# A change to a kernel

A Trainium2 kernel in raw Bass. Each change is traced through the code before it is run; then its result is given, and at the end why.

## The inputs

From the reference program:

~~~python
kernel_name = 'mk_gnn_resnorm_d2_gnn_r32_9b8321'
~~~

The reference program's inputs, by name, type and shape:

~~~text
x: float32 [3125, 128]
src: int32 [103125]
dst: int32 [103125]
edge_type_8: int32 [103125]
edge_weight: float32 [103125]
L0_gnn_conv_w: float32 [3, 128, 128]
L0_gnn_conv_b: float32 [3, 128]
L0_gnn_lin_w: float32 [128, 512]
L0_gnn_lin_b: float32 [128]
L1_gnn_bases: float32 [4, 128, 128]
L1_gnn_w_comp: float32 [8, 4]
~~~

## The kernel

This version passes the check below. Parts that the changes do not touch are left out, as marked.

~~~python
import concourse.bass as bass
from concourse import mybir
from contextlib import ExitStack
def build_program(nc, x, src, dst, etype, eweight, conv_w, conv_b, lin_w, lin_b, bases, w_comp, out):
    fp32, bf16 = mybir.dt.float32, mybir.dt.bfloat16
    i32, u32 = mybir.dt.int32, mybir.dt.uint32
    ALU = mybir.AluOpType
    ACT = mybir.ActivationFunctionType
    AX = mybir.AxisListType
    ds = bass.ds
    P = 128
    N, D = x.shape
    E = src.shape[0]
    LAYERS = conv_w.shape[0]
    RELS, NB = w_comp.shape
    BLK = 125
    NBLK = N // BLK
    ROWL = E // BLK
    TILES = -(-E // P)
    TPB = 33
    BT = 3
# ... lines 22 to 30 stand in the diff
    PAIRS = DH * DN // 2
    DC = TS + TS % 2
    EC = DC + PAIRS
# ... lines 34 to 40 stand in the diff
    QW = BW * NBLK
    WIN = 256
# ... lines 43 to 46 left out
    NSMP = E // SSTEP // BLK
    GRP = 4
    GN = GRP * BW
    NGRP = -(-(N // BW) // GRP)
    CH = 480
# ... lines 52 to 54 left out
    CW = [CH] * (NCH - 1) + [N - CH * (NCH - 1)]
# ... lines 56 to 60 left out
    WN = 48
    WBACK = 21
    LO = [P * j // TPB - WBACK for j in range(TPB)]
# ... lines 64 to 69 left out
    with ctx:
# ... lines 71 to 74 left out
        ps = ctx.enter_context(nc.psum_tensor("ps", [P, 8, 512], fp32))
        arena = sb("arena", [P, ADJ], bf16)
        hT = sb("hT", [P, N], fp32)
        dinv_all = sb("dinv_all", [P, N], fp32)
# ... lines 79 to 83 left out
        ident = sb("ident", [P, P], fp32)
# ... lines 85 to 96 left out
        def carve(byte, cols, dt, size):
            return arena[:, byte // 2:(byte + cols * size) // 2].bitcast(dt)
# ... lines 99 to 131 left out
        wposf = sb("wposf", [P, PG], fp32)
        wpos = sb("wpos", [P, PG], u32)
# ... lines 134 to 137 left out
                for a in range(2)] for s in range(SLOTS // 2)]
# ... lines 139 to 162 stand in the diff
        aggf = carve(120640, NB * P, fp32, 4).rearrange("p (b n) -> p b n", b=NB)
        aggD = carve(122688, NB * DN, fp32, 4).rearrange("p (b n) -> p b n", b=NB)
# ... lines 165 to 170 left out
        idxg = carve(124448, TPB, u32, 4)
        iota_w = carve(124608, CODES, fp32, 4)
        iota_l = carve(145280, BLK, fp32, 4)
        ystage = carve(125312, 2 * D, fp32, 4).rearrange("p (s d) -> p s d", s=2)
        ystageD = carve(126336, 2 * D, fp32, 4).rearrange("p (s d) -> p s d", s=2)
        gat = carve(127360, TPB * D, fp32, 4).rearrange("p (j d) -> p j d", j=TPB)
# ... lines 177 to 183 stand in the diff
        H4 = 12544
        g_h = [carve(H4 * l, N, fp32, 4) for l in range(LAYERS)]
        g_hs = carve(H4 * 3, N, fp32, 4)
        g_iota = carve(H4 * 4, N, fp32, 4)
        g_hot = carve(H4 * 5, N, fp32, 4)
        G0 = H4 * 6
        g_dst, g_src, g_w, g_ty = [carve(G0 + 3328 * a, TILES, dt, 4) for a, dt in enumerate((fp32, u32, fp32, fp32))]
# ... lines 191 to 250 left out
        s_back = [sem(f"reloaded{r}") for r in range(6)]
# ... lines 252 to 258 left out
        s_x1r = sem("x1_rows_loaded")
# ... lines 260 to 267 left out
        s_wjob = sem("node_windows_transposed")
        s_wev = sem("node_windows_copied")
        s_rel = sem("coefficients_of_layer_done")
        s_abs = sem("distances_ready")
        s_ho = sem("source_onehots_ready")
        s_md = sem("dense_moving_ready")
        s_sb = sem("quad_built")
        s_se = sem("quad_copied")
        s_dp = sem("dense_product_done")
        s_da = sem("dense_sum_copied")
        s_df = sem("dense_transformed")
        s_dv = sem("dense_variance")
        s_dsq = sem("dense_std")
        s_dy = sem("dense_normalised")
        s_dout = sem("dense_stored")
# ... lines 283 to 291 left out
        s_fv = sem("chunk_variance")
        s_fs = sem("chunk_std")
        s_y = sem("chunk_normalised")
        s_out = sem("chunk_stored")
# ... lines 296 to 325 left out
        def cover(j):
            need = min(N, (j + 1) * UBT * BLK)
# ... lines 328 to 333 stand in the diff
        GC = UBT * BLK
        GW = [min(N, GC * (c + 1)) - GC * c for c in range(NUB)]
        PASSES = 1 + LAYERS + NB
        def general_sp(sp):
# ... lines 338 to 342 left out
            sp.dma_start(g_bases[:, :, :], bases.rearrange("b i o -> i b o")).then_inc(e_ld, 16)
            sp.dma_start(g_linb[:, :], lin_b.rearrange("(o d) -> o d", o=1).broadcast_to([P, D])).then_inc(e_ld, 16)
# ... lines 345 to 353 left out
        def general_pool(pool):
            pool.wait_ge(s_x1d, 16 * NUB)
            nc.gpsimd.iota(g_iota[:, :], pattern=[[1, N]], base=0, channel_multiplier=0, allow_small_or_imprecise_dtypes=True).then_inc(e_io, 1)
# ... lines 357 to 371 left out
        def general_act(act):
            act.wait_ge(e_mm, TILES + 1)
            for c in range(NUB):
                ins = nc.scalar.activation(dinv_all[:, GC * c:GC * c + GW[c]], ps[:, c, 0:GW[c]], ACT.Sqrt, bias=onesf[:, 0:1])
# ... lines 376 to 395 left out
            def onehots(p):
                with dve.Fori(0, TILES) as t:
                    dve.wait_ge(e_mm, t + ((TILES + 1) * p + 1))
                    if p > 0:
                        V.tensor_copy(g_idx1[:, 0:1], g_src[:, ds(t, 1)]).then_inc(e_idx, 1)
                    if p <= LAYERS:
                        V.tensor_scalar(g_hot[:, :], g_iota[:, :], g_dst[:, ds(t, 1)], None, ALU.is_equal).then_inc(e_hot, 1)
                    else:
                        co = g_coef[:, ds(t, 1), p - 1 - LAYERS]
                        V.tensor_scalar(g_hot[:, :], g_iota[:, :], g_dst[:, ds(t, 1)], co, ALU.is_equal, ALU.mult).then_inc(e_hot, 1)
                dve.wait_ge(e_mm, (TILES + 1) * (p + 1))
# ... lines 407 to 463 left out
        def general_pe(pe):
# ... lines 465 to 508 left out
            for b in range(NB):
# ... lines 510 to 514 left out
                for j in range(NUB):
                    pe.wait_ge(e_lc, NUB * (1 + b) + j)
                    for q, s in enumerate(blocks_of(j)):
                        last = T.matmul(ps[0:BLK, 7, D * q:D * (q + 1)], g_hs[:, BLK * s:BLK * (s + 1)], g_bases[:, b, :], start=True, stop=True)
                    last.then_inc(e_lin, 1)
        @block.sync
        def _(sp):
# ... lines 522 to 532 left out
            sp.dma_start(compB[:, :], w_comp.rearrange("(o r) b -> o (r b)", o=1).broadcast_to([P, RELS * NB])).then_inc(s_wl, 16)
# ... lines 534 to 542 left out
            with nc.allow_non_contiguous_dma(reason="a column per row block"):
                sp.dma_start(dinv_col[0:BLK, :], dinv_d[0:N].rearrange("(s p) -> p s", p=BLK)).then_inc(s_dinvl, 16)
            sp.dma_start(dinv_all[:, :], dinv_d[0:N].rearrange("(o n) -> o n", o=1).broadcast_to([P, N])).then_inc(s_dinva, 16)
# ... lines 546 to 553 left out
            sp.dma_start(h_old[0], hT[:, :]).then_inc(s_hs, 16)
            A0 = NCH * (LAYERS - 1)
# ... lines 556 to 572 stand in the diff
                sp.dma_start(x1_d[b0 * BLK:b1 * BLK, :].rearrange("(s p) d -> p s d", p=BLK), xb[0:BLK, b0:b1, :]).then_inc(s_x1d, 16)
            FULL = P * (NCHK - 1)
            out_v = out[0:FULL, :].rearrange("(s p) d -> s p d", p=P)
            sp.wait_ge(s_flag, 1)
            covered = sp.value_load(flag[0:1, 0:1], min_val=0, max_val=1)
            with sp.If(covered == 1):
                sp.wait_ge(s_x1d, 16 * NUB)
# ... lines 580 to 595 stand in the diff
                sp.wait_ge(s_dout, 16 * DH)
# ... lines 597 to 674 left out
        def _(act):
# ... lines 676 to 695 left out
            for a in range(2):
                for q in range(3):
# ... lines 698 to 700 left out
                    for bb in range(nb):
                        ins = nc.scalar.copy(o[:, bb, :, :], ps[:, n % 7, 256 * bb:256 * bb + 256].rearrange("p (h g) -> p h g", h=2))
# ... lines 703 to 711 left out
            def write_block(c, i, slot):
# ... lines 713 to 715 left out
                at = i * (2 * GN) + slot * GN
                nc.scalar.copy(region[:, :, at:at + GN], ps[:, 3 + k % SLOTS, 0:GN * NBLK].rearrange("p (n s) -> p s n", s=NBLK), saturate=False).then_inc(s_ach, 1)
                counts = ps[:, 3 + k % SLOTS, 0:GN * NBLK]
                nc.scalar.activation(above[k % SLOTS], counts, ACT.Relu, bias=minus7[:, 0:1], accum_out=over[:, k:k + 1]).then_inc(s_adj, 1)
            def parts(l, t):
                if t < NUB:
                    b0, nb = blocks_of(t)[0], len(blocks_of(t))
                    act.wait_ge(s_uf, NUB * l + t + 1)
                    nc.scalar.copy(u[0:BLK, b0:b0 + nb, 0, :], work[0:BLK, t % 3, 0:nb * D].rearrange("p (s d) -> p s d", d=D)).then_inc(s_hi, 1)
                if 0 < t <= NUB:
                    b0, nb = blocks_of(t - 1)[0], len(blocks_of(t - 1))
                    act.wait_ge(s_r1, NUB * l + t)
                    nc.scalar.copy(u[0:BLK, b0:b0 + nb, 1, :], work[0:BLK, (t - 1) % 3, 0:nb * D].rearrange("p (s d) -> p s d", d=D)).then_inc(s_mid, 1)
# ... lines 729 to 747 left out
            for l in range(1, LAYERS):
                for t in range(NUB + 1):
                    parts(l, t)
# ... lines 751 to 757 stand in the diff
                if j < NUB:
                    b0, nb = blocks_of(j)[0], len(blocks_of(j))
                    act.wait_ge(s_var, j + 1)
                    nc.scalar.activation(rstd[0:BLK, b0:b0 + nb], mv[0:BLK, b0:b0 + nb, 1], ACT.Sqrt, bias=epst[0:BLK, 0:1]).then_inc(s_std, 1)
                if j > 0:
                    b0, nb = blocks_of(j - 1)[0], len(blocks_of(j - 1))
                    act.wait_ge(s_shift, j)
                    for q in range(b0, b0 + nb):
                        ins = nc.scalar.activation(xb[0:BLK, q, :], xb[0:BLK, q, :], ACT.Identity, bias=shift[0:BLK, q:q + 1], scale=rstd[0:BLK, q:q + 1])
                        ins.then_inc(s_x1, 1) if q == b0 + nb - 1 else ins.then_inc(s_ach, 1)
            act.wait_ge(s_flag, 1)
            covered = act.value_load(flag[0:1, 0:1], min_val=0, max_val=1)
            with act.If(covered == 1):
                act.wait_ge(s_zero, 4)
# ... lines 772 to 790 stand in the diff
                        else:
                            ins.then_inc(s_ach, 1)
                def root(c):
                    act.wait_ge(s_fv, c + 1)
                    nc.scalar.activation(fst[:, 8:9], fst[:, 7:8], ACT.Sqrt, bias=epst[:, 0:1]).then_inc(s_fs, 1)
                def root_dense(h):
                    act.wait_ge(s_dv, h + 1)
                    nc.scalar.activation(fstD[0:DN, 8:9], fstD[0:DN, 7:8], ACT.Sqrt, bias=epst[0:DN, 0:1]).then_inc(s_dsq, 1)
# ... lines 799 to 828 stand in the diff
                root_dense(DH - 1)
                root(NCHK - 1)
# ... lines 831 to 833 left out
        def _(dve):
            chain = [0]
            def link(ins):
                chain[0] = chain[0] + 1
                ins.then_inc(s_vch, 1)
                dve.wait_ge(s_vch, chain[0])
            def rolled(lo, hi, links, body):
                start = chain[0]
                with dve.Fori(lo, hi) as i:
                    chain[0] = (i - lo) * links + start
                    body(i)
                chain[0] = start + links * (hi - lo)
# ... lines 846 to 907 left out
            def onehots(k, pair, first, groups=2):
                if not first:
                    dve.wait_ge(s_blk, k - (SLOTS - 2))
                for a in range(2):
                    w = (P, QW)[a]
                    codes = sT[a][:, ds(k * 8, 8 * groups)].rearrange("p (j t) -> p j t", t=2)
                    V.tensor_tensor(hot[pair][a][:, 0:GRP * groups, 0:w, :], iota_v[:, None, 0:w, :].broadcast_to([P, GRP * groups, w, 2]),
                                    codes[:, :, None, :].broadcast_to([P, GRP * groups, w, 2]), ALU.is_equal).then_inc(s_hot, 1)
            def scaled(l, t):
# ... lines 917 to 920 left out
                bank = BANK0[t] if l == 0 else 5 + t % 3
# ... lines 922 to 941 left out
            def post(l, c):
                w, at = CW[c], CH * c
# ... lines 944 to 947 left out
                V.tensor_tensor(z, ps[:, agg_bank(l, c), 0:w], dinv_all[:, at:at + w], ALU.mult).then_inc(s_rd, 1)
                dve.wait_ge(s_rd, 2 * NCH * l + 2 * c + 1)
                V.tensor_scalar(m, z, b, 0.0, ALU.add, ALU.min).then_inc(s_rd, 1)
                dve.wait_ge(s_rd, 2 * NCH * l + 2 * c + 2)
                link(V.tensor_scalar(z, z, b, 0.0, ALU.add, ALU.max))
                link(V.tensor_tensor(h, h, z, ALU.add))
                dve.wait_ge(s_exp, NCH * l + c + 1)
# ... lines 955 to 967 stand in the diff
                        ins = V.scalar_tensor_tensor(cb, relw, s, cb, ALU.mult, ALU.add)
                    if r == RELS - 1 and b == NB - 1:
                        ins.then_inc(s_rel, 1)
                        dve.wait_ge(s_rel, 2 if dense else 1)
                    else:
                        link(ins)
            def windows():
                dve.wait_ge(s_wev, 4)
                dve.wait_ge(s_nid, 1)
                link(V.tensor_tensor(dstD[:, :], dstD[:, :], nodeD[:, :], ALU.subtract))
                link(V.tensor_scalar(insD[:, :], dstD[:, :], 0.0, None, ALU.is_ge))
                link(V.scalar_tensor_tensor(insD[:, :], dstD[:, :], 2.0, insD[:, :], ALU.is_lt, ALU.mult, accum_out=totals[:, 3:4]))
                link(V.tensor_tensor(wE[:, DC:EC], wE[:, DC:EC], insD[:, :], ALU.mult))
                link(V.tensor_scalar(srcHi[:, :], nloD[:, :], 0.5, 1.0 / BLK, ALU.add, ALU.mult))
# ... lines 982 to 988 stand in the diff
                if i == 1:
# ... lines 990 to 1015 left out
            dve.wait_ge(s_back[1], 48)
# ... lines 1017 to 1024 left out
            for c in range(NCH):
                post(L, c)
                if c == 0:
                    windows()
                    V.tensor_scalar(totals[:, 2:3], excess[:, :], 0.0, float(E) / P, ALU.is_equal, ALU.mult).then_inc(s_tot, 1)
                if c == 3:
                    dve.wait_ge(s_totp, 1)
                    link(V.tensor_scalar(flagf[0:1, 0:3], ps[0:1, 7, 0:3], float(E), None, ALU.is_equal))
# ... lines 1033 to 1043 stand in the diff
                    b0, nb = blocks_of(t)[0], len(blocks_of(t))
                    dve.wait_ge(s_lin, t + 1)
                    y = xb[0:BLK, b0:b0 + nb, :]
                    link(V.tensor_tensor(y, ps[0:BLK, 5 + t % 3, 0:nb * D].rearrange("p (s d) -> p s d", d=D), y, ALU.add))
                    for q in range(nb):
                        link(V.bn_stats(bnst[0:BLK, q, 0:6], xb[0:BLK, b0 + q, :]))
                    for q in range(nb):
                        ins = V.bn_aggr(mv[0:BLK, b0 + q, :], bnst[0:BLK, q, 0:6])
                        ins.then_inc(s_var, 1) if q == nb - 1 else link(ins)
                    dve.wait_ge(s_var, t + 1)
                if t > 0:
                    b0, nb = blocks_of(t - 1)[0], len(blocks_of(t - 1))
                    dve.wait_ge(s_std, t)
                    link(V.reciprocal(rstd[0:BLK, b0:b0 + nb], rstd[0:BLK, b0:b0 + nb]))
# ... lines 1058 to 1064 stand in the diff
            with dve.If(covered == 1):
                def indices(c, g, count=TPB):
                    a, w = GB[g], min(count, GB[g + 1]) - GB[g]
                    if w > 0:
                        V.tensor_copy(idxg[:, a:a + w], srcI[:, ds(c * TPB + a, w)]).then_inc(s_idx, 1)
# ... lines 1070 to 1072 left out
                def moving(c, q, head, n=BT):
                    if q >= MS:
                        dve.wait_ge(s_mu, c * TB + (q - MS + 1))
                    elif not head and q < TB % MS:
                        dve.wait_ge(s_mu, c * TB - (TB % MS - 1 - q))
# ... lines 1078 to 1094 stand in the diff
                def fold(c, batches=TB):
                    dve.wait_ge(s_mu, c * TB + batches)
                    link(V.tensor_tensor(acc[:, :], ps[:, 0, 0:NB * P], carry[:, :], ALU.add))
                    V.tensor_copy(carry[:, :], ps[:, 1, 0:NB * P]).then_inc(s_fold, 1)
                    dve.wait_ge(s_fold, c + 1)
                def stats(c):
# ... lines 1101 to 1105 left out
                    V.bn_aggr(fst[:, 6:8], fst[:, 0:6]).then_inc(s_fv, 1)
                def stats_dense(h):
                    dve.wait_ge(s_df, h + 1)
                    yv = ystageD[0:DN, 1, :]
                    link(V.tensor_tensor(yv, ps[0:DN, 3, 0:D], x1rD[0:DN, ds(h, 1), :].rearrange("p s d -> p (s d)"), ALU.add))
                    link(V.bn_stats(fstD[0:DN, 0:6], yv))
                    V.memset(fstD[0:DN, 10:11], 0.0)
                    V.bn_aggr(fstD[0:DN, 6:8], fstD[0:DN, 0:6]).then_inc(s_dv, 1)
                def norm_dense(h, first):
                    dve.wait_ge(s_dsq, h + 1)
                    link(V.reciprocal(fstD[0:DN, 9:10], fstD[0:DN, 8:9]))
                    if not first:
                        dve.wait_ge(s_dout, h * 16)
                    V.tensor_scalar(ystageD[0:DN, 0, :], ystageD[0:DN, 1, :], fstD[0:DN, 6:7], fstD[0:DN, 9:10], ALU.subtract, ALU.mult).then_inc(s_dy, 1)
                    dve.wait_ge(s_dy, h + 1)
                def norm(c, first):
                    dve.wait_ge(s_fs, c + 1)
                    link(V.reciprocal(fst[:, 9:10], fst[:, 8:9]))
                    if not first:
                        dve.wait_ge(s_out, c * 16)
# ... lines 1126 to 1164 stand in the diff
                norm_dense(DH - 1, False)
                stats(NCHK - 1)
                norm(NCHK - 1, False)
# ... lines 1168 to 1171 left out
        def _(pe):
            T = nc.tensor
            pe.wait_ge(s_const, 6)
            pe.wait_ge(s_cmp, NSMP)
            for b in range(UB):
                for k in range(NSMP):
                    last = T.matmul(ps[:, 7, b:b + 1], cmp[0:BLK, k, P * b:P * (b + 1)], ones[0:BLK, 0:1], start=(k == 0), stop=(k == NSMP - 1))
            last.then_inc(s_cnt, 1)
            n = 0
            def job(parts):
# ... lines 1182 to 1184 left out
                for o0, o1, src_ap, rows in parts:
                    last = T.transpose(ps[0:src_ap.shape[1], n % 7, o0:o1], src_ap, ident[0:rows, 0:rows])
                last.then_inc(s_job, 1)
# ... lines 1188 to 1234 left out
            def rows(l, c, s, first=False, end=False):
                for k in range(3):
                    last = one_row(l, c, s, k, first, end)
                return last
            def own_loops(l, c):
                lo, end = CH * c, CH * c + CW[c]
                while lo < end:
# ... lines 1242 to 1246 left out
                    lo = hi
# ... lines 1248 to 1276 left out
            for s in range(NBLK - 1):
# ... lines 1278 to 1283 stand in the diff
                for j in range(NUB):
                    pe.wait_ge(s_h, l * NCH + (cover(j) - NCH))
                    if j >= 3:
                        pe.wait_ge(s_uf, NUB * l + j - 2)
# ... lines 1288 to 1303 stand in the diff
                    for s in range(NBLK - 1):
                        if c == 0 and s % UBT == 0:
                            pe.wait_ge(s_u, NUB * l + s // UBT + 1)
                        rows(l, c, s, first=(s == 0))
# ... lines 1308 to 1310 left out
                    rows(l, c, NBLK - 1, end=True).then_inc(s_agg, 1)
# ... lines 1312 to 1318 stand in the diff
                    pe.wait_ge(s_var, j - 2)
                for q, s in enumerate(blocks_of(j)):
                    for k in range(LAYERS + 1):
                        hk = h_old[k] if k < LAYERS else hT
                        last = T.matmul(ps[0:BLK, 5 + j % 3, D * q:D * (q + 1)], hk[:, BLK * s:BLK * (s + 1)], linT[:, k, :],
                                        start=(k == 0), stop=(k == LAYERS))
                last.then_inc(s_lin, 1)
            pe.wait_ge(s_flag, 1)
            covered = pe.value_load(flag[0:1, 0:1], min_val=0, max_val=1)
            with pe.If(covered == 1):
                pe.wait_ge(s_zero, 4)
                pe.wait_ge(s_x1, NUB)
                def tile(c, j, count):
                    q = j // BT
                    if j % BT == 0:
                        pe.wait_ge(s_g[q], c * (16 * BT) + 16 * min(BT, count - j))
# ... lines 1335 to 1337 left out
                    for bank, a, b in cuts:
                        if a >= b:
                            continue
                        o = ps[:, bank, 0:NB * P].rearrange("p (b n) -> p b n", b=NB)[:, :, a + off[bank]:b + off[bank]]
                        last = T.matmul(o, gat[:, j, :], mov[:, q % MS, j % BT, :, a - LO[j]:b - LO[j]], start=False, stop=False, skip_group_check=True)
# ... lines 1343 to 1352 stand in the diff
                                        movD[:, k % 2, i, :, :].rearrange("p b v -> p (b v)"), start=True, stop=True)
                    last.then_inc(s_sb, 1)
                def dense(s, half):
                    last = T.matmul(ps[:, 5, 0:NB * DN].rearrange("p (b n) -> p b n", b=NB), xb[0:BLK, s, :],
# ... lines 1357 to 1401 stand in the diff
        'L0_gnn_lin_b', 'L1_gnn_bases', 'L1_gnn_w_comp']
# ... lines 1403 to 1421 left out
~~~

## The check

Each version is built for the chip and then run in the instruction-level simulator with its race detector on. The run must end, and the outputs must be finite and agree with the reference within bounds. A version can fail by a data race, a semaphore race, a deadlock, NaN or inf, wrong values, a read of memory that it has not written, or a refusal by the build. The simulator fills memory that was never written with NaN and refuses most reads of bytes that still belong to an earlier tile.

## Change 1, to the kernel above

~~~diff
--- before.py
+++ after.py
@@ -22,9 +22,9 @@
     TB = TPB // BT
     GB = [0, 12, 24, TPB]
     DN = 64
-    DH = 16
+    NCHK = 13
+    DH = 2 * (NCHK - 1)
     SN = N - DN * DH
-    NCHK = -(-SN // P)
     LNODES = SN - P * (NCHK - 1)
     LTILES = -(-(LNODES * TPB) // P) + 6
     TS = TPB * (NCHK - 1) + LTILES
@@ -34,7 +34,8 @@
     QD = 8
     CODES = 2 * NBLK
     PG = PAIRS // P
-    assert NCHK == DH + 1 and DN == 8 * QD and PAIRS == P * PG
+    QC = 2 * QD
+    assert NCHK == -(-SN // P) and DN == 8 * QD and PAIRS == P * PG
     PADN = 4095
     assert N == NBLK * BLK and E == ROWL * BLK and 0 < LNODES <= P
     BW = 5
@@ -139,24 +140,25 @@
         iota_v = uflat[:, 2560:2560 + 2 * P].rearrange("p (v t) -> p v t", t=2)
         over = uflat[:, 2560 + 2 * P:2560 + 2 * P + 2 * NGRP].bitcast(fp32)
         above = [arena[:, 74000 // 2 + 500 * s:74000 // 2 + 500 * (s + 1)] for s in range(SLOTS)]
-        RB = CH * NBLK * 2
-        h_old = [carve(RB * l, N, fp32, 4) for l in range(LAYERS)]
-        basesS = carve(12544, NB * D, fp32, 4).rearrange("p (b d) -> p b d", b=NB)
-        srcI = carve(14592, TS, u32, 4)
-        dl = carve(16800, TS, fp32, 4)
-        hiD = carve(19008, PAIRS, fp32, 4)
-        nloD = carve(21056, PAIRS, fp32, 4)
-        rawD = [carve((48000, 50048, 52096, 56576)[a], PAIRS, dt, 4).rearrange("p (g e) -> p g e", g=PG) for a, dt in enumerate((i32, i32, i32, fp32))]
-        rawDf = [carve((48000, 50048, 52096, 56576)[a], PAIRS, fp32, 4).rearrange("p (g e) -> p g e", g=PG) for a in range(4)]
-        tyE = carve(RB + 12544, EC, fp32, 4)
-        wE = carve(RB + 16800, EC, fp32, 4)
-        linbB = carve(RB + 21056, D, fp32, 4)
-        nodeD = carve(RB + 21568, PAIRS, fp32, 4)
-        dstD = hiD
+        h_old = [carve(at, N, fp32, 4) for at in (0, 18944, 48000)]
+        basesS = carve(94016, NB * D, fp32, 4).rearrange("p (b d) -> p b d", b=NB)
+        srcI = carve(12544, TS, u32, 4)
+        dl = carve(14208, TS, fp32, 4)
+        nloD = carve(15872, PAIRS, fp32, 4)
+        hiD = carve(90880, PAIRS, fp32, 4)
+        RAWD = (48000, 51072, 60544, 63616)
+        rawD = [carve(RAWD[a], PAIRS, dt, 4).rearrange("p (g e) -> p g e", g=PG) for a, dt in enumerate((i32, i32, i32, fp32))]
+        rawDf = [carve(RAWD[a], PAIRS, fp32, 4).rearrange("p (g e) -> p g e", g=PG) for a in range(4)]
+        tyE = carve(31456, EC, fp32, 4)
+        wE = carve(36192, EC, fp32, 4)
+        linbB = carve(40928, D, fp32, 4)
+        nodeD = carve(41440, PAIRS, fp32, 4)
+        dstD = carve(44512, PAIRS, fp32, 4)
         insD = carve(78592, PAIRS, fp32, 4)
-        srcHi = carve(80640, PAIRS, fp32, 4)
-        coef = carve(2 * RB + 12544, NB * EC, fp32, 4).rearrange("p (b t) -> p b t", b=NB)
-        sD = [carve(at, DN * NB * NBLK, fp32, 4).rearrange("p (m n) -> p m n", n=DN) for at in (23104, 78144)]
+        srcHi = carve(81664, PAIRS, fp32, 4)
+        coefS = carve(71840, NB * DC, fp32, 4).rearrange("p (b t) -> p b t", b=NB)
+        coefD = carve(78592, NB * PAIRS, fp32, 4).rearrange("p (b t) -> p b t", b=NB)
+        sD = [carve(at, DN * NB * NBLK, fp32, 4).rearrange("p (m n) -> p m n", n=DN) for at in (18944, 44544)]
         xb = carve(103744, NBLK * D, fp32, 4).rearrange("p (s d) -> p s d", s=NBLK)
         acc = carve(116544, NB * P, fp32, 4)
         carry = carve(118592, NB * P, fp32, 4)
@@ -177,7 +179,7 @@
         zeros = arena[:, 144256 // 2:144256 // 2 + 512]
         x1r = carve(0, NCHK * D, fp32, 4).rearrange("p (s d) -> p s d", s=NCHK)
         x1rD = dinv_all[:, 0:DH * D].rearrange("p (s d) -> p s d", s=DH)
-        hotD = dinv_all[:, DH * D:DH * D + 8 * BLK].rearrange("p (s i v) -> p s i v", s=2, i=4)
+        hotD = carve(96128, 8 * BLK, fp32, 4).rearrange("p (s i v) -> p s i v", s=2, i=4)
         MS = 4
         mov = hT[:, 0:MS * BT * NB * WN].rearrange("p (s i b w) -> p s i b w", s=MS, i=BT, b=NB)
         movD = u[:, :, :, :].rearrange("p s k d -> p (s k d)")[:, 0:2 * 8 * NB * CODES].bitcast(fp32).rearrange("p (s i b w) -> p s i b w", s=2, i=4, b=NB)
@@ -328,6 +330,9 @@
             return -(-need // CH)
         def blocks_of(j):
             return range(UBT * j, min(NBLK, UBT * (j + 1)))
+        def three(r):
+            a = 1 if r == 0 else 5
+            return ps[:, a:a + 3, :].rearrange("p k n -> p (k n)")
         def agg_bank(l, c):
             return c % 3 if l == 0 else c % 5
         block = ctx.enter_context(nc.Block())
@@ -556,17 +561,17 @@
             sp.wait_ge(s_edst, 80)
             sp.dma_start(srcI[:, :], edge_d[1][:, 0:TS]).then_inc(s_back[0], 16)
             sp.dma_start(dl[:, :], edge_d[0][:, 0:TS]).then_inc(s_back[0], 16)
-            sp.dma_start(basesS[:, :, :], bases.rearrange("b i o -> i b o")).then_inc(s_back[0], 16)
             sp.dma_start(wE[:, 0:DC], edge_d[3][:, 0:DC]).then_inc(s_back[1], 16)
             sp.dma_start(tyE[:, 0:DC], edge_d[2][:, 0:DC]).then_inc(s_back[1], 16)
             sp.dma_start(linbB[:, :], lin_b.rearrange("(o d) -> o d", o=1).broadcast_to([P, D])).then_inc(s_back[1], 16)
             for l in range(1, LAYERS):
                 sp.wait_ge(s_h, NCH * l)
                 if l == LAYERS - 1:
-                    sp.wait_ge(s_wjob, 4)
+                    sp.wait_ge(s_wjob, 2)
                 sp.dma_start(h_old[l], hT[:, :]).then_inc(s_hs, 16)
             sp.wait_ge(s_agg, A0 + 4)
             sp.dma_start(xb[0:BLK], x.rearrange("(s p) d -> p s d", p=BLK)).then_inc(s_back[4], 16)
+            sp.dma_start(basesS[:, :, :], bases.rearrange("b i o -> i b o")).then_inc(s_back[4], 16)
             for j in range(NUB):
                 b0, b1 = blocks_of(j)[0], blocks_of(j)[-1] + 1
                 sp.wait_ge(s_x1, j + 1)
@@ -580,16 +585,14 @@
                 sp.dma_start(x1r[:, 0:NCHK - 1, :], x1_d[0:FULL, :].rearrange("(s p) d -> p s d", p=P)).then_inc(s_x1r, 16)
                 sp.dma_start(x1r[0:LNODES, NCHK - 1, :], x1_d[FULL:SN, :]).then_inc(s_x1r, 16)
                 sp.dma_start(x1rD[0:DN], x1_d[SN:N, :].rearrange("(s p) d -> p s d", p=DN)).then_inc(s_x1r, 16)
-                sp.wait_ge(s_y, 1)
-                sp.dma_start(out[0:P, :], ystage[:, 0, :]).then_inc(s_out, 16)
                 out_w = out[SN:N, :].rearrange("(s p) d -> s p d", p=DN)
-                with sp.Fori(1, NCHK - 1) as c:
-                    sp.wait_ge(s_dy, c)
-                    sp.dma_start(out_w[ds(c - 1, 1), :, :].rearrange("s p d -> (s p) d"), ystageD[0:DN, 0, :]).then_inc(s_dout, 16)
-                    sp.wait_ge(s_y, c + 1)
-                    sp.dma_start(out_v[ds(c, 1), :, :].rearrange("s p d -> (s p) d"), ystage[:, 0, :]).then_inc(s_out, 16)
-                sp.wait_ge(s_dy, DH)
-                sp.dma_start(out[N - DN:N, :], ystageD[0:DN, 0, :]).then_inc(s_dout, 16)
+                with sp.Fori(1, NCHK) as c:
+                    sp.wait_ge(s_dy, c * 2 - 1)
+                    sp.dma_start(out_w[ds(c * 2 - 2, 1), :, :].rearrange("s p d -> (s p) d"), ystageD[0:DN, 0, :]).then_inc(s_dout, 16)
+                    sp.wait_ge(s_y, c)
+                    sp.dma_start(out_v[ds(c - 1, 1), :, :].rearrange("s p d -> (s p) d"), ystage[:, 0, :]).then_inc(s_out, 16)
+                    sp.wait_ge(s_dy, c * 2)
+                    sp.dma_start(out_w[ds(c * 2 - 1, 1), :, :].rearrange("s p d -> (s p) d"), ystageD[0:DN, 0, :]).then_inc(s_dout, 16)
                 sp.wait_ge(s_y, NCHK)
                 sp.dma_start(out[FULL:SN, :], ystage[0:LNODES, 0, :]).then_inc(s_out, 16)
                 sp.wait_ge(s_out, 16 * NCHK)
@@ -751,7 +754,7 @@
                 if l == LAYERS - 1:
                     for a, o in enumerate((dstD, nloD, tyE[:, DC:EC], wE[:, DC:EC])):
                         act.wait_ge(s_wjob, a + 1)
-                        nc.scalar.copy(o, ps[:, 1 + a, 0:PAIRS]).then_inc(s_wev, 1)
+                        nc.scalar.copy(o, three(a // 2)[:, PAIRS * (a % 2):PAIRS * (a % 2 + 1)]).then_inc(s_wev, 1)
                 for c in range(NCH):
                     exps(l, c)
             for j in range(NUB + 1):
@@ -772,19 +775,19 @@
                 nc.scalar.copy(ps[:, 4, 0:CODES], iota_w[:, :]).then_inc(s_iw, 1)
                 def onehots(c, k):
                     for i in range(4):
-                        ins = nc.scalar.activation(hotD[:, k % 2, i, :], iota_l[:, :], ACT.Abs, bias=nloD[:, ds(c * (4 * QD) + (4 * k + i), 1)])
+                        ins = nc.scalar.activation(hotD[:, k % 2, i, :], iota_l[:, :], ACT.Abs, bias=nloD[:, ds(c * (4 * QC) + (4 * k + i), 1)])
                         if i == 3:
                             ins.then_inc(s_abs, 1)
                         else:
                             ins.then_inc(s_ach, 1)
-                    act.wait_ge(s_abs, c * QD + (k + 1))
+                    act.wait_ge(s_abs, c * QC + (k + 1))
                     hq = hotD[:, k % 2, :, :].rearrange("p i v -> p (i v)")
                     nc.scalar.activation(hq, hq, ACT.Relu, bias=onesf[:, 0:1], scale=-1.0).then_inc(s_ho, 1)
-                def evict(c, k, half):
-                    act.wait_ge(s_sb, c * QD + (k + 1))
+                def evict(c, k):
+                    act.wait_ge(s_sb, c * QC + (k + 1))
                     for w in range(2):
-                        at = 8 * k + 4 * w
-                        o = sD[half][0:BLK, :, at:at + 4].rearrange("p m (n t) -> p m n t", t=2)
+                        at = 8 * (k % QD) + 4 * w
+                        o = sD[k // QD][0:BLK, :, at:at + 4].rearrange("p m (n t) -> p m n t", t=2)
                         ins = nc.scalar.copy(o, ps[0:BLK, 6 + w, 0:2 * NB * CODES].rearrange("p (n m t) -> p m n t", n=2, t=2))
                         if w == 1:
                             ins.then_inc(s_se, 1)
@@ -799,30 +802,30 @@
                 def copy_dense(h):
                     act.wait_ge(s_dp, h + 1)
                     nc.scalar.copy(aggD[:, :, :].rearrange("p b n -> p (b n)"), ps[:, 5, 0:NB * DN]).then_inc(s_da, 1)
-                def chunk(c, rank, half, following=True):
-                    for k in range(QD):
-                        if k == 0 and rank >= 2:
-                            act.wait_ge(s_dp, c - 1)
-                        evict(c, k, half)
-                        if k < QD - 2:
+                def chunk(c, first, following=True):
+                    for k in range(QC):
+                        if k == 0 and not first:
+                            copy_dense(c * 2 - 2)
+                        if k == QD and not first:
+                            copy_dense(c * 2 - 1)
+                        evict(c, k)
+                        if k < QC - 2:
                             onehots(c, k + 2)
                         elif following:
-                            onehots(c + 1, k + 2 - QD)
-                        if k == 0 and rank >= 2:
-                            root_dense(c - 2)
-                        if k == 4 and rank >= 1:
+                            onehots(c + 1, k + 2 - QC)
+                        if k == 3 and not first:
+                            root_dense(c * 2 - 2)
+                        if k == 8 and not first:
                             root(c - 1)
-                        if k == 6 and rank >= 1:
-                            copy_dense(c - 1)
+                        if k == 12 and not first:
+                            root_dense(c * 2 - 1)
                 onehots(0, 0)
                 onehots(0, 1)
-                chunk(0, 0, 0)
-                chunk(1, 1, 1)
-                with act.Fori(1, DH // 2 - 1) as i:
-                    chunk(i * 2, 2, 0)
-                    chunk(i * 2 + 1, 2, 1)
-                chunk(DH - 2, 2, 0)
-                chunk(DH - 1, 2, 1, following=False)
+                chunk(0, True)
+                with act.Fori(1, NCHK - 2) as c:
+                    chunk(c, False)
+                chunk(NCHK - 2, False, following=False)
+                copy_dense(DH - 2)
                 root_dense(DH - 2)
                 root(NCHK - 2)
                 copy_dense(DH - 1)
@@ -955,13 +958,13 @@
                 V.scalar_tensor_tensor(h, m, -1.0, h, ALU.add, ALU.add).then_inc(s_h, 1)
                 dve.wait_ge(s_h, NCH * l + c + 1)
             def relation(r, dense):
-                lo, n, k = (DC, PAIRS, 1) if dense else (0, DC, 2)
-                part = lambda v: v.rearrange("p (k n) -> p k n", k=k)
-                relw = ps[:, 5:5 + k, 0:n // k]
+                lo, n, coef = (DC, PAIRS, coefD) if dense else (0, DC, coefS)
+                part = lambda v: v.rearrange("p (k n) -> p k n", k=2)
+                relw = ps[:, 5:7, 0:n // 2]
                 link(V.scalar_tensor_tensor(relw, part(tyE[:, lo:lo + n]), float(r), part(wE[:, lo:lo + n]), ALU.is_equal, ALU.mult))
                 for b in range(NB):
                     s = compB[:, r * NB + b:r * NB + b + 1]
-                    cb = part(coef[:, b, lo:lo + n])
+                    cb = part(coef[:, b, :])
                     if r == 0:
                         ins = V.tensor_scalar(cb, relw, s, None, ALU.mult)
                     else:
@@ -982,7 +985,6 @@
                 link(V.tensor_scalar(srcHi[:, :], srcHi[:, :], -0.5, MAGIC, ALU.add, ALU.add))
                 link(V.tensor_scalar(srcHi[:, :], srcHi[:, :], MAGIC, None, ALU.subtract))
                 link(V.scalar_tensor_tensor(nloD[:, :], srcHi[:, :], float(BLK), nloD[:, :], ALU.mult, ALU.subtract))
-                link(V.scalar_tensor_tensor(hiD[:, :], srcHi[:, :], 2.0, dstD[:, :], ALU.mult, ALU.add))
                 link(V.tensor_tensor(totals[:, 1:2], totals[:, 1:2], totals[:, 3:4], ALU.add))
             for i in range(GPC // 2):
                 onehots(2 * i, i % 2, i < 2)
@@ -1033,11 +1035,13 @@
                     link(V.tensor_tensor(flagf[0:1, 0:1], flagf[0:1, 0:1], flagf[0:1, 1:2], ALU.mult))
                     link(V.tensor_tensor(flagf[0:1, 0:1], flagf[0:1, 0:1], flagf[0:1, 2:3], ALU.mult))
                     V.tensor_copy(flag[0:1, 0:1], flagf[0:1, 0:1]).then_inc(s_flag, 1)
+                if c == 1:
+                    link(V.scalar_tensor_tensor(hiD[:, :], srcHi[:, :], 2.0, dstD[:, :], ALU.mult, ALU.add))
                 if 1 <= c <= RELS // 2:
                     relation(2 * c - 2, True)
                     relation(2 * c - 1, True)
                 if c == RELS // 2 + 1:
-                    dve.wait_ge(s_back[4], 16)
+                    dve.wait_ge(s_back[4], 32)
                     link(V.tensor_tensor(xb[0:BLK], xb[0:BLK], linbB[0:BLK, None, :].broadcast_to([BLK, NBLK, D]), ALU.add))
             for t in range(NUB + 1):
                 if t < NUB:
@@ -1058,7 +1062,7 @@
                     V.scalar_tensor_tensor(shift[0:BLK, b0:b0 + nb], mv[0:BLK, b0:b0 + nb, 0], -1.0, rstd[0:BLK, b0:b0 + nb],
                                            ALU.mult, ALU.mult).then_inc(s_shift, 1)
             dve.wait_ge(s_x1, NUB)
-            dve.wait_ge(s_back[0], 48)
+            dve.wait_ge(s_back[0], 32)
             before = chain[0]
             dve.wait_ge(s_flag, 1)
             covered = dve.value_load(flag[0:1, 0:1], min_val=0, max_val=1)
@@ -1078,17 +1082,17 @@
                     for i in range(n):
                         ins = V.scalar_tensor_tensor(mov[:, q % MS, i, :, :], ps[:, 4:5, 0:WN].broadcast_to([P, NB, WN]),
                                                      dl[:, ds(c * TPB + (BT * q + i), 1)],
-                                                     coef[:, :, ds(c * TPB + (BT * q + i), 1)].broadcast_to([P, NB, WN]),
+                                                     coefS[:, :, ds(c * TPB + (BT * q + i), 1)].broadcast_to([P, NB, WN]),
                                                      ALU.is_equal, ALU.mult)
                         if i == n - 1:
                             ins.then_inc(s_m, 1)
                 def quad(c, k, head):
                     if not head or k >= 2:
-                        dve.wait_ge(s_sb, c * QD + (k - 1))
+                        dve.wait_ge(s_sb, c * QC + (k - 1))
                     for i in range(4):
                         ins = V.scalar_tensor_tensor(movD[:, k % 2, i, :, :], ps[:, 4:5, 0:CODES].broadcast_to([P, NB, CODES]),
-                                                     hiD[:, ds(c * (4 * QD) + (4 * k + i), 1)],
-                                                     coef[:, :, ds(c * (4 * QD) + (DC + 4 * k + i), 1)].broadcast_to([P, NB, CODES]),
+                                                     hiD[:, ds(c * (4 * QC) + (4 * k + i), 1)],
+                                                     coefD[:, :, ds(c * (4 * QC) + (4 * k + i), 1)].broadcast_to([P, NB, CODES]),
                                                      ALU.is_equal, ALU.mult)
                         if i == 3:
                             ins.then_inc(s_md, 1)
@@ -1126,39 +1130,42 @@
                     V.tensor_scalar(ystage[:, 0, :], ystage[:, 1, :], fst[:, 6:7], fst[:, 9:10], ALU.subtract, ALU.mult).then_inc(s_y, 1)
                     dve.wait_ge(s_y, c + 1)
                 def chunk(c, rank, count=TPB, following=TPB):
-                    at_stats, at_norm = (7, 9) if count == TPB else (6, 6)
+                    full = count == TPB
                     for q in range(-(-count // BT)):
+                        if q == 0 and full:
+                            quad(c, 0, rank == 0)
                         moving(c, q, rank == 0, min(BT, count - BT * q))
-                        if count == TPB:
-                            for k in range(QD):
-                                if (4 * k + 3) // BT == q:
-                                    quad(c, k, rank == 0)
                         if q == 0 and rank >= 1:
                             indices(c, 1, count)
-                        if q == 1 and rank >= 1:
                             fold(c - 1)
                             indices(c, 2, count)
-                        if q == 2 and rank >= 2:
-                            stats_dense(c - 2)
+                        if full:
+                            for k in range(1, QC):
+                                if (2 * k - 1) // BT == q:
+                                    quad(c, k, rank == 0)
                         if q == 3 and rank >= 1:
+                            stats_dense(c * 2 - 2)
+                        if q == 4 and rank >= 1:
                             dve.wait_ge(s_mu, c * TB + 2)
                             V.tensor_tensor(aggf[:, :, :].rearrange("p b n -> p (b n)"), ps[:, 2, 0:NB * P], acc[:, :], ALU.add).then_inc(s_af, 1)
-                        if q == 5 and rank >= 2:
-                            norm_dense(c - 2, rank == 2)
-                        if q == at_stats and rank >= 1:
-                            if rank == 1:
-                                dve.wait_ge(s_x1r, 48)
+                        if q == 5 and rank >= 1:
+                            norm_dense(c * 2 - 2, rank == 1)
+                        if q == 6 and rank >= 1:
                             stats(c - 1)
-                        if q == at_norm and rank >= 1:
+                        if q == (8 if full else 6) and rank >= 1:
                             norm(c - 1, rank == 1)
                         if q == 7:
                             indices(c + 1, 0, following)
+                        if q == 9 and rank >= 1:
+                            stats_dense(c * 2 - 1)
+                        if q == 10 and rank >= 1:
+                            norm_dense(c * 2 - 1, False)
                 chunk(0, 0)
+                dve.wait_ge(s_x1r, 48)
                 chunk(1, 1)
-                chunk(2, 2)
-                rolled(3, NCHK - 2, 7, lambda c: chunk(c, 3))
-                chunk(NCHK - 2, 3, following=LTILES)
-                chunk(NCHK - 1, 3, count=LTILES, following=0)
+                rolled(2, NCHK - 2, 10, lambda c: chunk(c, 2))
+                chunk(NCHK - 2, 2, following=LTILES)
+                chunk(NCHK - 1, 2, count=LTILES, following=0)
                 fold(NCHK - 1, -(-LTILES // BT))
                 V.tensor_copy(aggf[:, :, :].rearrange("p b n -> p (b n)"), acc[:, :]).then_inc(s_af, 1)
                 stats_dense(DH - 1)
@@ -1278,6 +1285,12 @@
                 rows(0, NCH - 1, s, first=(s == 0))
             own_loops(0, NCH - 1)
             rows(0, NCH - 1, NBLK - 1, end=True).then_inc(s_agg, 1)
+            def node_windows(turn):
+                for a in (2 * turn, 2 * turn + 1):
+                    for g in range(PG):
+                        at = PAIRS * (a % 2) + P * g
+                        last = T.transpose(three(turn)[:, at:at + P], rawDf[a][:, g, :], ident[:, :])
+                    last.then_inc(s_wjob, 1)
             for l in range(1, LAYERS):
                 if l > 1:
                     pe.wait_ge(s_rel, l - 1)
@@ -1288,16 +1301,15 @@
                     products(l, j)
                 if l == LAYERS - 1:
                     pe.wait_ge(s_wflt, 3)
-                    for a in range(4):
-                        for g in range(PG):
-                            last = T.transpose(ps[:, 1 + a, P * g:P * (g + 1)], rawDf[a][:, g, :], ident[:, :])
-                        last.then_inc(s_wjob, 1)
+                    node_windows(0)
                 for c in range(NCH):
                     if l == LAYERS - 1 and c == 1:
-                        pe.wait_ge(s_wev, 4)
+                        node_windows(1)
+                        pe.wait_ge(s_wev, 2)
                     if c >= 5:
                         pe.wait_ge(s_rd, 2 * NCH * l + 2 * (c - 5) + 1)
                     if l == LAYERS - 1 and c == 3:
+                        pe.wait_ge(s_wev, 4)
                         pe.wait_ge(s_tot, 3)
                         pe.wait_ge(s_dl, 1)
                         T.matmul(ps[0:1, 7, 0:3], onesf[:, 0:1], totals[:, 0:3], start=True, stop=True).then_inc(s_totp, 1)
@@ -1312,7 +1324,8 @@
             pe.wait_ge(s_flag, 1)
             pe.wait_ge(s_rel, LAYERS - 1)
             pe.wait_ge(s_hs, 16 * LAYERS + 16)
-            pe.wait_ge(s_back[0], 48)
+            pe.wait_ge(s_back[0], 32)
+            pe.wait_ge(s_back[4], 32)
             for j in range(NUB):
                 pe.wait_ge(s_h, NCH * (LAYERS - 1) + cover(j))
                 if j >= 3:
@@ -1343,10 +1356,10 @@
                     if j % BT == BT - 1 or j == count - 1:
                         last.then_inc(s_mu, 1)
                 def quad(c, k, head):
-                    pe.wait_ge(s_ho, c * QD + (k + 1))
-                    pe.wait_ge(s_md, c * QD + (k + 1))
+                    pe.wait_ge(s_ho, c * QC + (k + 1))
+                    pe.wait_ge(s_md, c * QC + (k + 1))
                     if not head or k >= 1:
-                        pe.wait_ge(s_se, c * QD + k)
+                        pe.wait_ge(s_se, c * QC + k)
                     for i in range(4):
                         at = NB * CODES * (i % 2)
                         last = T.matmul(ps[0:BLK, 6 + i // 2, at:at + NB * CODES], hotD[:, k % 2, i, :],
@@ -1357,45 +1370,64 @@
                                     sD[half][0:BLK].rearrange("p (b v) n -> p b v n", b=NB)[:, :, s, :], start=(s == 0), stop=(s == NBLK - 1))
                     if s == NBLK - 1:
                         last.then_inc(s_dp, 1)
-                def finish(c, rank):
+                def finish(c):
                     pe.wait_ge(s_af, c + 1)
-                    if rank >= 2:
-                        pe.wait_ge(s_dv, c)
                     for b in range(NB):
                         last = T.matmul(ps[:, 3, 0:D], aggf[:, b, :], basesS[:, b, :], start=(b == 0), stop=(b == NB - 1))
                     last.then_inc(s_fin, 1)
                 def finish_dense(h):
                     pe.wait_ge(s_da, h + 1)
-                    pe.wait_ge(s_fv, h + 1)
                     for b in range(NB):
                         last = T.matmul(ps[0:DN, 3, 0:D], aggD[:, b, :], basesS[:, b, :], start=(b == 0), stop=(b == NB - 1))
                     last.then_inc(s_df, 1)
-                def chunk(c, rank, half, count=TPB):
+                def chunk(c, rank, count=TPB):
+                    full = count == TPB
+                    if full:
+                        quad(c, 0, rank == 0)
                     if rank >= 1:
+                        pe.wait_ge(s_se, c * QC)
+                        pe.wait_ge(s_da, c * 2 - 1)
+                        for s in range(4):
+                            dense(s, 1)
                         pe.wait_ge(s_fold, c)
                     for bank in (2, 0, 1):
                         T.matmul(ps[:, bank, 0:NB * P], zeros[:, 0:P], zeros[:, 0:NB * P], start=True, stop=False, skip_group_check=True)
                     for j in range(count):
                         tile(c, j, count)
                         if rank >= 1:
-                            if j == 4:
-                                pe.wait_ge(s_se, c * QD)
-                            for s in ((j - 4,) if count == TPB else (2 * j - 8, 2 * j - 7)):
+                            if j == 1:
+                                if rank >= 2:
+                                    pe.wait_ge(s_dv, c * 2 - 2)
+                                finish_dense(c * 2 - 2)
+                            for s in (2 * j, 2 * j + 1):
+                                if 4 <= s < NBLK:
+                                    dense(s, 1)
+                            if j == 13:
+                                pe.wait_ge(s_dv, c * 2 - 1)
+                                finish(c - 1)
+                            if j == 20:
+                                pe.wait_ge(s_fv, c)
+                                finish_dense(c * 2 - 1)
+                        if full:
+                            if j % 2 == 1 and j < 2 * QC - 1:
+                                quad(c, (j + 1) // 2, rank == 0)
+                            if j == 16:
+                                pe.wait_ge(s_se, c * QC + QD)
+                                if rank >= 1:
+                                    pe.wait_ge(s_da, c * 2)
+                            for s in (2 * j - 32, 2 * j - 31):
                                 if 0 <= s < NBLK:
-                                    dense(s, 1 - half)
-                        if count == TPB and j % 4 == 3 and j // 4 < QD:
-                            quad(c, j // 4, rank == 0)
-                        if j == 14 and rank >= 1:
-                            finish(c - 1, rank)
-                    if rank >= 1:
-                        finish_dense(c - 1)
-                chunk(0, 0, 0)
-                chunk(1, 1, 1)
-                with pe.Fori(1, DH // 2) as i:
-                    chunk(i * 2, 2, 0)
-                    chunk(i * 2 + 1, 2, 1)
-                chunk(NCHK - 1, 2, 0, LTILES)
-                finish(NCHK - 1, 2)
+                                    dense(s, 0)
+                    if not full:
+                        pe.wait_ge(s_fv, c)
+                        finish_dense(c * 2 - 1)
+                chunk(0, 0)
+                chunk(1, 1)
+                with pe.Fori(2, NCHK - 1) as c:
+                    chunk(c, 2)
+                chunk(NCHK - 1, 2, LTILES)
+                pe.wait_ge(s_dv, DH)
+                finish(NCHK - 1)
             with pe.Else():
                 general_pe(pe)
 _INS = ['x', 'src', 'dst', 'edge_type_8', 'edge_weight', 'L0_gnn_conv_w', 'L0_gnn_conv_b', 'L0_gnn_lin_w',
~~~

### Trace

1. Hunks in order.
- Constants: `NCHK = 13`, `DH = 24`, `QC = 16`, new assert.
- Arena offsets: `h_old`, `basesS`, `srcI`, `dl`, `nloD`, `hiD`, `rawD`, `tyE`, `wE`, `linbB`, `nodeD`, `dstD`, `srcHi`, `sD`; `coef` split into `coefS` and `coefD`.
- `hotD` moves into the arena.
- `three(r)`: PSUM banks 1-3 or 5-7 viewed as 1536 columns.
- SP: `basesS` load moves to `s_back[4]`; `s_wjob` wait becomes 2; the store loop does two dense stores a trip.
- ACT: window copies read `three`; `QC` counts; `chunk` rewritten.
- DVE: `relation`; `hiD` moves to `c == 1`; `s_back` counts; `quad`, `chunk`, `rolled(..., 10, ...)`.
- PE: `node_windows` in two turns, `s_wev` waits, `s_back` waits, `quad`, `finish`, `chunk`.

2. Numbers. The old offsets (`xb` 12800 bytes, `acc` 2048 bytes, `H4` 12544) give N=3125, NBLK=25, D=128, NB=4. Then SN=1589, ceil(1589/128)=13, LNODES=53, LTILES=20, TS=DC=416, PAIRS=768, PG=6, EC=1184. The assert holds.

3. Arena bytes.
- `srcI` 12544-14208, `dl` to 15872, `nloD` to 18944, `h_old[1]` to 31444.
- `tyE` 31456-36192, `wE` to 40928, `linbB` to 41440, `nodeD` to 44512, `dstD` to 47584.
- `h_old[2]` 48000-60500 covers `rawD[0]` and `rawD[1]` (48000-54144) only, and `sp.wait_ge(s_wjob, 2)` puts both transposes first.
- `coefS` 71840-78496, `coefD` 78592-90880, `hiD` to 93952, `basesS` 94016-96064, `hotD` 96128-100128.
- Does `coefD[:, 1]` destroy `srcHi` (81664-84736) too early? The linked `hiD` instruction at `c == 1` reads it before `relation(0, True)` starts, so no.
- `sD` 18944-70144 is first written by `evict` after `s_sb`, which follows the PE reads of `h_old`.
- The placement of `region` in the arena is left out.

4. Window transposes against their copies. PE, `node_windows(0)`:
- a=0: `at = 0 + P*g`, columns 0-767, which is bank 1 and bank 2 columns 0-255; then `last.then_inc(s_wjob, 1)`.
- a=1: columns 768-1535; g=0 and g=1 write bank 2 columns 256-511, the rest bank 3. No wait stands between a=0 and a=1.

ACT, a=0: `act.wait_ge(s_wjob, a + 1)` is a wait for 1, then the copy of `three(0)[:, 0:768]` reads banks 1 and 2 on all 128 partitions. Is that read of bank 2 ordered with the PE writes to bank 2 for a=1? The ACT waits before it are `s_uf` and `s_r1` in `parts`, raised by the stages after `products`, and they say nothing about the transposes. PE meets `pe.wait_ge(s_wev, 2)` only at `c == 1`, after the writes are issued. The Trainium skill, "PSUM — Partial Sum Buffer", states that two engines on one bank and quadrant at once collide even at disjoint columns, and that the guard must go by bank. In the old code window a had bank `1 + a` alone. The new packing leaves a TensorE write and a ScalarE read of bank 2 unordered. Turn 1 repeats it in bank 6: the a=2 copy waits for `s_wjob` 3 and reads banks 5-6 while a=3 writes banks 6-7. This is a bank conflict.

5. Other users of those banks.
- Banks 1-3 before turn 0: the last `products` waits for `s_h` at `l * NCH`, so the earlier layer's `post` reads are done.
- Banks 5-7 before turn 1: the `c == 0` rows wait for `s_u` up to the last group.
- Aggregation into bank 1 at c=1 follows `s_wev` 2; the totals matmul into bank 7 follows `s_wev` 4.
- `relw` in banks 5-6 (384 columns each) follows `windows()`, which waits for `s_wev` 4.
- A cycle? `post(L, 0)` needs `s_exp`, ACT first needs `s_wjob` 4, and PE raises that at c=1 with no DVE wait of this layer's `post` in front. No cycle forms.
- A ScalarE read across two banks is allowed by the Trainium skill, "Advanced Engine Details and Errata".

6. `s_back`. `s_back[0]` now has two DMAs, and both printed waits are 32. `s_back[4]` has two DMAs, and DVE and PE wait for the full 32.

7. Link count. The old 7 is fold 1, `stats_dense` 2, `norm_dense` 1, `norm` 1, leaving 2 for `stats`. The new body has 1 + 2·2 + 2·1 + 2 + 1 = 10, which matches.

8. Tail loop, c=1.
- PE `quad(1,0)` needs `s_md` 17 (DVE q=0, after `s_sb` 15) and `s_se` 16.
- `s_da` 1 comes from `copy_dense(0)` after `s_dp` 1, raised at j=28 of chunk 0 (s=24).
- Half 1 takes s=0-3, then s=4 at j=2 through s=24 at j=12, giving `s_dp` 2.
- ACT `copy_dense(1)` at k=8 waits for that before `evict` rewrites `sD[1]`; half 0 restarts bank 5 at j=16 after `s_da` 2.
- Bank 3 goes `finish_dense(0)` at j=1, `s_dv` 1, `finish(0)` at j=13, `s_fv` 1, `finish_dense(1)` at j=20; the next chunk waits for `s_dv` 2.
- `aggD` is rewritten after `s_dp` counts raised by matmuls later than the previous `finish_dense`; matmuls complete in program order by the PSUM page.

9. Cycles in a middle chunk. ACT `root` at k=8 needs DVE q=6, whose quad 10 needs `s_sb` +9 (PE quad 8, j=15), which needs evict 7 and one-hot 8, both issued earlier. ACT `root_dense` at k=12 needs DVE q=9, whose quad 15 needs `s_sb` +14 (PE quad 13), which needs evict 12 and one-hot 13, both issued earlier. DVE quads k=1..15 map to q=0..9, all present. Every wait can be met.

10. Last chunk, c=12, count 20. DVE q=0..6 runs `stats_dense(22)`, `norm_dense(22)`, `stats(11)`, `norm(11)`. ACT gives `copy_dense(22)`, `root_dense(22)`, `root(11)`, `copy_dense(23)`. PE ends with `s_fv` 12, `finish_dense(23)`, `s_dv` 24, `finish(12)`. SP trips c=1..12 store `out_w` 0..23 and `out_v` 0..11, so `s_dout` reaches 384 = 16·24 and `s_out` reaches 208 with the final store. The counts agree.

11. Weighing. The constants, arena reuse, DMA counts and tail schedule close on printed lines. One fault stays: the ACT copy of window 0 reads bank 2 while the PE transposes of window 1 write it, with nothing ordering them, and likewise bank 6. It is met in the last layer, before any changed tail code. The columns are disjoint, so the values could survive if only bytes were compared, but the missing order is there on every schedule. The forecast is a data race by PSUM bank conflict.

Verdict before the run: it fails with a data race (chance of passing: 22 in 100).

### Result

The version failed with a data race.

~~~text
PsumBankConflict: PSUM bank conflict (core 0): Activation READ(ps) and the earlier PE WRITE(ps) both use PSUM bank 2, partitions 0-31, and nothing orders them: the earlier instruction is PE instruction #2680 and engine Activation is only synchronized with PE instructions through #2678.
Prior Instruction I-9851 :  PE Matmult out=[dt.float32@ps_set+1408:[[4096, 128], [1, 128]]] in=[dt.float32@ident_set:[[128, 128], [1, 128]], dt.float32@arena_set+12896:[[39250, 128], [1, 128]]] start_tensor_calc=True stop_tensor_calc=True is_transpose=True tile_size=(128, 128) tile_position=(0, 0) 
Current Instruction I-1466 : ACT TensorCopy wait:S[node_windows_transposed]>=1 out=[dt.float32@arena_set+11128:[[39250, 128], [1, 768]]] in=[dt.float32@ps_set+512:[[4096, 128], [1, 768]]]  update:S[node_windows_copied]++1
~~~

## Trying a fix

Step 4 of the trace found this fault. The ACT copy of columns 0-767 waits only for `node_windows_transposed` 1, so ACT knows PE through #2678, while PE #2680 transposes into bank 2. The wait must cover both windows of a turn; the same line then cures bank 6.

~~~diff
--- before.py
+++ after.py
@@ -754,5 +754,5 @@
                 if l == LAYERS - 1:
                     for a, o in enumerate((dstD, nloD, tyE[:, DC:EC], wE[:, DC:EC])):
-                        act.wait_ge(s_wjob, a + 1)
+                        act.wait_ge(s_wjob, 2 * (a // 2) + 2)
                         nc.scalar.copy(o, three(a // 2)[:, PAIRS * (a % 2):PAIRS * (a % 2 + 1)]).then_inc(s_wev, 1)
                 for c in range(NCH):
~~~

Copies 0 and 1 now wait for count 2, copies 2 and 3 for count 4, so no transpose of a turn can meet a read of its shared bank. PE raises each pair without waiting for a copy between them, and raises 4 before its wait for `s_wev` 2, so no cycle forms. The remaining risk is a second fault in the moved arena regions, whose adjacency layout is left out, or in the rewritten tail, which the first run never reached. Chance of passing: 77 in 100.

The patched version passed the check.

The run confirms that waits of 2, 2, 4, 4 remove the bank 2 fault, and the whole check passes with the moved arena and the new tail; the patched version was not run on a chip. The patch cures the fault. It gives up the overlap of the first copy of a turn with the second window's transposes. A PE wait for the first copy between the two windows would do as well. Bank 6's conflict never showed in a run.

## Why change 1 failed

The rule is the Trainium skill's, "PSUM — Partial Sum Buffer": a guard goes by bank and quadrant, because two engines there at once collide even at disjoint columns.

Before the change window a had bank `1 + a` alone, so a wait for `a + 1` covered every transpose into the bank that the copy read. Packed end to end at 768 columns, two windows share a bank.

On a chip, accesses that overlap in time would give status 1004 and mostly wrong data for the reader, by that page.

The trace in hindsight. Step 4 decided it, and the result settles the doubt of step 11: the check goes by bank, not by bytes. Left-out lines carried step 4's list of earlier ACT waits, step 5's cycle check and its `s_u` wait for the last group (the printed loop stops before block `NBLK - 1`, and `UBT` is not printed), step 7's 2 links for `stats`, got by subtraction, and step 9's "Every wait can be met", since lines of `tile` and `stats` are left out; step 3 left `region` open. So step 11 is wrong that the arena reuse and the tail schedule close on printed lines. The patched version keeps the code of steps 3 and 6 to 10 and passes, which settles those for the simulator only.

To carry over. When PSUM results are packed end to end, map each one to its banks and quadrants, and check that every access by another engine to a bank and quadrant that a reader reads is ordered before or after that read, the next result's writes included.
